# A change to a kernel

A Trainium2 kernel in raw Bass. Each change is traced through the code before it is run; then its result is given, and at the end why.

## The inputs

From the reference program:

~~~python
kernel_name = 'mk_flamingo_gated_d1_seqx_r8_e6acc1'
~~~

The reference program's inputs, by name, type and shape:

~~~text
x: float32 [16, 56, 128]
ctx_1024: float32 [16, 1500, 128]
mask_BxS2_bf1: bool [16, 1500]
g_xattn: float32 [1]
g_ffn: float32 [1]
L0_xattn_ln1_s: float32 [128]
L0_xattn_ln1_b: float32 [128]
L0_xattn_lnc_s: float32 [128]
L0_xattn_lnc_b: float32 [128]
L0_xattn_Wq: float32 [128, 1024]
L0_xattn_Wkv: float32 [128, 2048]
L0_xattn_null_kv: float32 [2, 64]
L0_xattn_Wo: float32 [1024, 128]
L0_xattn_lno_s: float32 [128]
L0_xattn_lno_b: float32 [128]
L0_ffn_wr: float32 [128, 8]
L0_ffn_br: float32 [8]
L0_ffn_w1: float32 [8, 128, 512]
L0_ffn_b1: float32 [8, 512]
L0_ffn_w2: float32 [8, 512, 128]
L0_ffn_b2: float32 [8, 128]
~~~

## The kernel

This version passes the check below. Parts that the changes do not touch are left out, as marked.

~~~python
import concourse.bass as bass
from concourse import mybir
from contextlib import ExitStack
def gated_cross_attention_moe_kernel(nc, x, ctx, mask, cols, rows, Wq, Wkv, Wo, wr, w1, b1, w2, b2,
                                     ident_f32, ident_f16, before, ramps, out):
    fp32, fp16 = mybir.dt.float32, mybir.dt.float16
    ALU = mybir.AluOpType
    ACT = mybir.ActivationFunctionType
    AX = mybir.AxisListType.X
    B, NQ, D = x.shape
    NKEY = ctx.shape[1]
    INNER = Wq.shape[1]
    H = 16
    DH = INNER // H
    NP = H // 2
    E, _, F = w1.shape
    FC = F // 128
# ... lines 18 to 25 left out
    TT = 2 * NQ
    NT = B // 2
    NTOK = B * NQ
    GT = NT // 2
    ND = NT - 1
    TL = ND - 1
    NU = (ND * TT + E * (TT - 1)) // TT
    NS = NU * TT
# ... lines 34 to 49 left out
    with es:
        def sb(name, shape, dt=fp32):
            return es.enter_context(nc.sbuf_tensor(name, shape, dt))
        def sem(name):
            return es.enter_context(nc.semaphore(name))
# ... lines 55 to 75 left out
        Gh = sb("Gh", [D, H, D], fp16)
        Gl = sb("Gl", [D, H, D], fp16)
# ... lines 78 to 88 left out
        mneg = sb("mneg", [128, RT], fp16)
# ... lines 90 to 95 left out
        ysl = raw_f[:, 0:NU * D].rearrange("p (j d) -> p j d", d=D)
        yg = raw_f[:, NU * D:(NU + ND) * D].rearrange("p (t d) -> p t d", d=D)
        idf = sb("idf", [128, 128])
        idh = sb("idh", [128, 128], fp16)
        T = sb("T", [D, D])
# ... lines 101 to 113 left out
        xsT = early[:, 0:NS].bitcast(fp16).rearrange("p (a n) -> p a n", a=2)
# ... lines 115 to 120 left out
        xn = sb("xn", [TT, NT, D])
        st8 = sb("st8", [TT, NT, 6])
        mu8 = sb("mu8", [TT, NT])
        rs8 = sb("rs8", [TT, NT])
# ... lines 125 to 132 stand in the diff
        b2t = sb("b2t", [64, D], fp16)
        b2hl = sb("b2hl", [TT, D], fp16)
        tri = sb("tri", [TT, TT], fp16)
        ones = sb("ones", [TT, TT], fp16)
        ramp_s = sb("ramp_s", [TT, NU + 1])
        jrow, prow = ramp_s[:, 0:NU], ramp_s[:, NU:NU + 1]
        sel_e = sb("sel_e", [TT, E, TT], fp16)
        sgate = sb("sgate", [TT, D])
        bgate = sb("bgate", [TT, D])
        sc7 = sb("sc7", [TT, ND])
        eqm = sb("eqm", [TT, ND, E])
        erow = sb("erow", [TT, E])
        esel = sb("esel", [TT, ND])
        oneh = sb("oneh", [TT, NT, E], fp16)
        pick = sb("pick", [TT, E])
# ... lines 148 to 151 left out
        slot_f = sb("slot_f", [TT, ND])
        slot_i = sb("slot_i", [TT, ND], mybir.dt.int32)
        cmp = sb("cmp", [TT, NU, E])
        ej = sb("ej", [TT, NU])
        ej_i = sb("ej_i", [1, NU], mybir.dt.int32)
        st1 = sb("st1", [TT, 6])
        mv = sb("mv", [TT, 4, 2])
        rr = sb("rr", [TT, 4])
        acc = T[0:TT, :]
        wst = sb("wst", [D, 2, F])
# ... lines 162 to 174 stand in the diff
        A = es.enter_context(nc.psum_tensor("A", [128, 2, 512], fp32))
        X = es.enter_context(nc.psum_tensor("X", [128, 2, 512], fp32))
        ld_x = sem("ld_x")
        ld_wq = sem("ld_wq")
# ... lines 179 to 227 left out
        a_copied = sem("a_copied")
        a2_copied = sem("a2_copied")
# ... lines 230 to 259 left out
        xhl_done = sem("xhl_done")
# ... lines 261 to 268 left out
        div_done = sem("div_done")
# ... lines 270 to 274 left out
        sel_done = sem("sel_done")
        xs_clear = sem("xs_clear")
        xs_out = sem("xs_out")
        xs_in = sem("xs_in")
# ... lines 279 to 284 stand in the diff
        ye_ready = sem("ye_ready")
        ev_done = sem("ev_done")
        comb_done = sem("comb_done")
        fin_done = sem("fin_done")
        class Chain:
            def __init__(self, s, wait_ge):
                self.sem, self.wait_ge, self.base, self.n = s, wait_ge, 0, 0
# ... lines 292 to 297 left out
        def waiter(eng, gate):
            def wait_ge(s, value):
                eng.wait_ge(s, value)
                if not isinstance(value, int):
                    eng.sem_inc(gate, 1)
# ... lines 303 to 309 stand in the diff
                        prev=b >= 0, wexp=(b >= 0 and b % 2 == 0 and b <= B - 4) or b == B - 3,
                        wload=(b >= 0 and b % 2 == 1 and b < B - 4) or b == B - 4,
                        clear=b == B - 4, residual=b == B - 3, tokens=b == B - 2, dispatch=b == B - 1)
# ... lines 313 to 316 left out
        def iterate(eng, body, last):
            for b in (-1, 0, 1):
                body(b, b % 2, flags(b))
            with eng.Fori(2, last - 1, 2) as i:
                body(i, 0, STEADY[0])
                body(i + 1, 1, STEADY[1])
# ... lines 323 to 329 stand in the diff
        def _(sp):
            sp.dma_start(x_s[:, :, :], x_v).then_inc(ld_x, 16)
            sp.dma_start(Wq_s, Wq).then_inc(ld_wq, 16)
            def first_context(p):
                sp.dma_start(raw[0:SPREAD, p], ctx_v[p, 0:SPREAD]).then_inc(ld_ctx[p], 16)
                sp.dma_start(raw[SPREAD:CK, p], ctx_v[p, SPREAD:CK]).then_inc(ld_tail[p], 16)
            first_context(0)
            sp.dma_start(Wkv_s[:, 0:INNER], Wkv[:, 0:INNER]).then_inc(ld_wk, 16)
            sp.dma_start(Wkv_s[:, INNER:2 * INNER], Wkv[:, INNER:2 * INNER]).then_inc(ld_wv, 16)
            first_context(1)
            sp.dma_start(Wo_s[:, :, :], Wo.rearrange("(t p) n -> p t n", p=128)).then_inc(ld_wo, 16)
            with nc.allow_non_contiguous_dma("the mask's 12-byte runs"):
                sp.dma_start(mask_s[:, 1:B, :], mask[1:B].rearrange("b (p c) -> p b c", c=NC)).then_inc(ld_m, 16)
            wait_ge = waiter(sp, sp_gate)
            def load_expert(b):
                e2 = 0 if isinstance(b, int) and b < 0 else 2 * (E - 1) if isinstance(b, int) and b == B - 4 else b + 1
                if not (isinstance(e2, int) and e2 == 0):
                    wait_ge(wsplit, e2)
                def part(v, rows):
                    flat = v.rearrange("e p f -> (e p f)") if len(v.shape) == 3 else v.rearrange("e f -> (e f)")
                    size = int(v.shape[-1]) * (int(v.shape[1]) if len(v.shape) == 3 else 1)
                    at = e2 * (size // 2)
                    return flat[at:at + rows] if isinstance(at, int) else flat[bass.ds(at, rows)]
                sp.dma_start(wst[:, 0, :], part(w1, D * F).rearrange("(d f) -> d f", f=F)).then_inc(ld_we, 16)
                sp.dma_start(wst[:, 1, :].rearrange("p (f d) -> p f d", d=D),
                             part(w2, F * D).rearrange("(f p d) -> p f d", p=128, d=D)).then_inc(ld_we, 16)
                sp.dma_start(w0[:, :], part(w1, F).unsqueeze(0).partition_broadcast(128)).then_inc(ld_we, 16)
                sp.dma_start(b1st[0:1, :], part(b1, F).unsqueeze(0)).then_inc(ld_we, 16)
            def move_null(n, p):
                wait_ge(null_done, 2 * n + 2)
                sp.dma_start(mx4[:, p, 3, :], nullrow[0:1, :].rearrange("o (r t) -> o r t", t=RT)).then_inc(null_in, 16)
            def turn(p, half, parts=(0, 1)):
                cs = slice(0, ZC) if half == 0 else slice(ZC, NC)
                for i in parts:
                    z, zT, landed = ((z_hi, zTh, zth_in), (z_lo, zTl, ztl_in))[i]
                    sp.dma_start_transpose(zT[:, p, cs, :],
                                           z[:, p, cs, :].rearrange("p c d -> p (c d)")).then_inc(landed[p][half], 16)
            def body(b, p, f):
                if f["tail"]:
                    wait_ge(a_copied, b)
                    wait_ge(a2_copied, b)
                    if f["b_ge2"]:
                        wait_ge(tot_done, b - 1)
                    sp.dma_start(S7[:, :], Af[0:1, :].rearrange("o (r t) -> o r t", t=RT)).then_inc(s7_in, 16)
                if f["load"]:
                    wait_ge(zc_done, b + 2)
                    wait_ge(stats_done, b + 2)
                    sp.dma_start(raw[:, 1 - p], ctx_v[b + 3]).then_inc(ld_ctx[1 - p], 16)
# ... lines 378 to 380 left out
                if f["tail"]:
                    wait_ge(r_done, b)
                    sp.dma_start(r_dram[0, :].rearrange("(r t) -> r t", t=RT), R7[:, :]).then_inc(r_out, 16)
# ... lines 384 to 386 left out
                    sp.dma_start(Rb[:, :], r_dram[0:1, :].partition_broadcast(128)).then_inc(rb_in, 16)
# ... lines 388 to 395 left out
                if f["clear"]:
                    sp.wait_ge(fold_done, 1)
                    sp.dma_start(xs_dram.rearrange("(j p) d -> p j d", p=TT),
                                 xhl[:, 0, :, :].rearrange("p a d -> p (a d)").unsqueeze(1)
                                 .broadcast_to([TT, NU, 2 * D])).then_inc(xs_clear, 16)
                if f["wload"]:
                    load_expert(b)
            sp.wait_ge(split1h_done, 1)
            turn(0, 0, (0,))
            sp.wait_ge(split1_done, 1)
            turn(0, 0, (1,))
            sp.wait_ge(split2_done, 1)
            turn(0, 1)
            sp.dma_start(rows_s[:, :], rows.partition_broadcast(TT)).then_inc(ld_f, 16)
            for dst, src in ((wr_s[:, :], wr), (wr0[:, :], wr[0:1, :].partition_broadcast(128)),
                             (b2f[0:E, :], b2), (b2f[32:32 + E, :], b2), (tri[:, :], before),
                             (ramp_s[:, :], ramps)):
                sp.dma_start(dst, src).then_inc(ld_f, 16)
            load_expert(-1)
            move_null(0, 0)
            iterate(sp, body, B - 4)
            b = B
            sp.wait_ge(xs_out, 16 * ND)
            sp.dma_start_transpose(xsT, xs_dram[:, :]).then_inc(xs_in, 16)
# ... lines 420 to 426 stand in the diff
            sp.wait_ge(fin_done, 2)
            sp.dma_start(out_v[:, ND:NT, :], xn[:, ND:NT, :]).then_inc(out_done, 16)
            sp.wait_ge(out_done, 32)
        @block.gpsimd
        def _(pool):
            wait_ge = waiter(pool, pool_gate)
            ch = Chain(pool_step, wait_ge)
            def ln_small(s, m, r, t1, t2, eps, done=None, gain=1.0):
                n = m.shape[1]
                ch.link(pool.tensor_tensor(t1, s[:, :, 1], s[:, :, 4], ALU.add))
                ch.link(pool.tensor_scalar(m, t1, 0.5, 0.0, ALU.mult, ALU.add))
                ch.link(pool.tensor_tensor(t1, s[:, :, 1], s[:, :, 4], ALU.subtract))
                ch.link(pool.tensor_tensor(t2, t1, t1, ALU.mult))
                ch.link(pool.tensor_scalar(t1, t2, D / 4.0, float(D) * eps, ALU.mult, ALU.add))
                ch.link(pool.tensor_tensor(t2, s[:, :, 2], s[:, :, 5], ALU.add))
                ch.link(pool.tensor_tensor(t2, t1, t2, ALU.add))
                ch.link(pool.tensor_scalar(t1, t2, gain / D, 0.0, ALU.mult, ALU.add))
# ... lines 444 to 449 left out
            def centre(p):
                ins = pool.tensor_tensor(zf[:, :, :], raw[:, p], wide(mu[:, :]), ALU.subtract)
# ... lines 452 to 455 left out
            def split(n, p, c0, done, hi_done=None):
                c1 = NC if c0 else ZC
                cols = mcol[:, n, c0:c1] if isinstance(n, int) else \
                    mcol[:, :, :].rearrange("p b c -> p (b c)")[:, bass.ds(n * NC + c0, c1 - c0)]
                ch.link(pool.tensor_copy(zh[:, p, c0:c1, 0], cols))
                hi, lo, z = zh[:, p, c0:c1, 1:D], zl[:, p, c0:c1, 1:D], zf[:, c0:c1, 1:D]
                ins = pool.tensor_scalar(hi, z, 1.0, 0.0, ALU.mult, ALU.add)
# ... lines 463 to 467 left out
                pool.tensor_tensor(lo, z, hi, ALU.subtract).then_inc(done, 1)
            def normalise(u):
                ch.link(pool.tensor_tensor(An[:, :, :], Af[:, :].rearrange("d (h n) -> d h n", n=NQ),
                                           Rb[:, :].rearrange("d (h n) -> d h n", n=NQ), ALU.mult))
                ch.link(pool.tensor_scalar(Anh[:, :, u, :], An[:, :, :], 1.0, 0.0, ALU.mult, ALU.add))
                pool.tensor_tensor(Anl[:, :, u, :], An[:, :, :], Anh[:, :, u, :], ALU.subtract).then_inc(an_done, 1)
            def total(n, p):
# ... lines 475 to 478 left out
                pool.tensor_tensor(tot7[:, :], S7[:, :], P07[:, p, :], ALU.add).then_inc(tot_done, 1)
            def null_exponent(n, p):
# ... lines 481 to 483 left out
                pool.tensor_tensor(t7[:, :], mneg[:, :], mx4[:, p, 3, :], ALU.add).then_inc(t7_done, 1)
            def split_expert(b):
                e2 = 2 * (E - 1) if isinstance(b, int) and b == B - 3 else b
# ... lines 487 to 493 stand in the diff
                ch.link(pool.tensor_copy(hi, w))
                pool.tensor_tensor(lo, w, hi, ALU.subtract).then_inc(wsplit, 2)
            ch.link(pool.memset(mhalf[:, :], -0.5))
# ... lines 497 to 512 left out
            e1, e2 = 1e-5, 1e-6
            ln_tiles(0, e1 * e2 / (1 + e2), 0, NT, 1 + e2)
            pool.wait_ge(c0_var, 1)
            pool.tensor_tensor(rs[:, :], tmp1[:, :], mhalf[0:CK, 0:NC], ALU.pow).then_inc(c0_rs, 1)
            def halves(i, cs):
                pool.wait_ge(xt_copied, i + 1)
                ch.link(pool.tensor_scalar(xTh[:, cs], xT[:, cs], 1.0, 0.0, ALU.mult, ALU.add))
                pool.tensor_tensor(xTl[:, cs], xT[:, cs], xTh[:, cs], ALU.subtract).then_inc(xhl_done, 1)
            halves(0, slice(0, GT * TT))
            halves(1, slice(GT * TT, NTOK))
# ... lines 523 to 572 left out
            def root(k):
                pool.wait_ge(mom_done, k + 1)
                pool.tensor_tensor(rr[:, k:k + 1], mv[:, k, 1:2], mhalf[0:TT, 0:1], ALU.pow).then_inc(root_done, 1)
            def null_row():
                pool.wait_ge(slot_done, B)
                pool.tensor_tensor(nullrow[:, :], nullrow[:, :], qh[0:1, 1, :], ALU.add).then_inc(nrow_done, 1)
# ... lines 579 to 582 left out
            def residual():
# ... lines 584 to 588 left out
                pool.tensor_tensor(x_s[:, ts, :], x_s[:, ts, :], y, ALU.add).then_inc(x1_done, 1)
            def tokens():
# ... lines 591 to 599 left out
                pool.tensor_tensor(xhl[:, ts, 1, :], v, xhl[:, ts, 0, :], ALU.subtract).then_inc(tok_split, 1)
# ... lines 601 to 607 left out
            def constants():
                pool.wait_ge(ld_f, 16 * 7)
                pool.wait_ge(tanh_done, 1)
                ch.link(pool.memset(b2hl[:, :], 0.0))
                for r0 in (0, 32):
                    ch.link(pool.tensor_scalar(b2f[r0:r0 + E, :], b2f[r0:r0 + E, :], W_SCALE, 0.0, ALU.mult, ALU.add))
                ch.link(pool.tensor_scalar(b2hl[0:E, :], b2f[0:E, :], 1.0, 0.0, ALU.mult, ALU.add))
                ch.link(pool.tensor_scalar(b2t[32:32 + E, :], b2f[32:32 + E, :], 1.0, 0.0, ALU.mult, ALU.add))
                ch.link(pool.tensor_tensor(b2hl[32:32 + E, :], b2f[32:32 + E, :], b2t[32:32 + E, :], ALU.subtract))
                ch.link(pool.tensor_tensor(wr_s[:, :], wr_s[:, :], wr0[:, :], ALU.subtract))
# ... lines 618 to 622 left out
                ch.link(pool.memset(oneh[:, ND, :], 0.0))
# ... lines 624 to 626 left out
                pool.tensor_tensor(x_s[:, :, :], x_s[:, :, :], along(bgate[:, :], NT), ALU.add).then_inc(fold_done, 1)
# ... lines 628 to 632 left out
            ch.link(pool.tensor_scalar(Mh[:, :, :], M[:, :, :], 1.0, 0.0, ALU.mult, ALU.add))
            pool.tensor_tensor(Ml[:, :, :], M[:, :, :], Mh[:, :, :], ALU.subtract).then_inc(m_split, 1)
# ... lines 635 to 641 left out
                body(i, 0, STEADY[0])
                assert ch.n == PER + SPLIT_STEPS
                body(i + 1, 1, STEADY[1])
                assert ch.n == PER2
# ... lines 646 to 653 stand in the diff
                    out=yg[:, t, :], out_offset=None, in_=ys_dram[:, :],
                    in_offset=bass.IndirectOffsetOnAxis(ap=slot_i[:, t:t + 1], axis=0)).then_inc(yg_in, 16)
        @block.scalar
        def _(act):
# ... lines 658 to 662 left out
            def weights_copy(s):
                dst = (WqT, WkT, WvT)[s // 2]
                act.wait_ge(wt_ready, s + 1)
                act.activation(dst[:, 4 * (s % 2):4 * (s % 2) + 4, :].rearrange("p t d -> p (t d)"),
                               X[:, s % 2, :], ACT.Copy,
# ... lines 668 to 675 left out
            xt_copy(0, A[:, 0], 0, GT, ln1_s, ln1_b)
            xt_copy(1, A[:, 1], GT, NT, ln1_s, ln1_b)
            for s in range(4):
                h0 = 8 * (s // 2) + s % 2
                act.wait_ge(g_ready, s + 1)
                act.activation(Gh[:, h0:h0 + 7:2, :], S[:, s, :].rearrange("p (t d) -> p t d", d=D),
# ... lines 682 to 684 left out
            def scores_of(c):
                return S[0:CK, 2 * (c % 2):2 * (c % 2) + 2, 0:HR]
# ... lines 687 to 720 left out
            def body(b, p, f):
                nb, np_ = b + 1, 1 - p
                for c in range(NC):
# ... lines 724 to 739 left out
                    if c == 10 and not f["main"]:
                        act.wait_ge(nv_ready, 1)
                        act.activation(NVb[:, :], A[0:TT, 0, 0:D], ACT.Copy).then_inc(m_copied, 1)
# ... lines 743 to 748 left out
                    if f["tokens"] and c == 10:
                        xt_copy(2, X[:, 1], 0, GT, 1.0, 0.0)
                        xt_copy(3, X[:, 0], GT, ND, 1.0, 0.0)
# ... lines 752 to 754 left out
            def shifts(nb, np_):
                act.wait_ge(mt_ready, nb + 1)
                act.activation(qh[0:1, np_, :].rearrange("o (r t) -> o r t", t=RT),
                               X[0:1, :, :].rearrange("o a r -> o (a r)")[:, 0:R]
# ... lines 759 to 762 left out
            def a_copy(b, b_ge1):
# ... lines 764 to 766 left out
                act.activation(Af[:, 0:HR], A[:, 0, 0:HR], ACT.Copy).then_inc(a_copied, 1)
            for j in range(2):
                query_hi(0, 0, j, S[:, 2 + j, 0:HR])
            for j in range(2):
                null_scores(j, S[0:1, 2 + j, 0:HR])
# ... lines 772 to 778 left out
            with act.Fori(2, B - 3, 2) as i:
                body(i, 0, STEADY[0])
                body(i + 1, 1, STEADY[1])
            body(B - 2, 0, flags(B - 2))
# ... lines 783 to 790 stand in the diff
                    act.wait_ge(ye_ready, u - 3)
                act.activation(gh[:, u % 4, 0:FC * TT], s, ACT.Copy).then_inc(gh_done, 1)
            def an_hi(a):
                hs = slice(a * H // 2, (a + 1) * H // 2)
                act.wait_ge(div_done, a + 1)
                act.activation(Anh[:, hs, 1, :], An[:, hs, :], ACT.Copy).then_inc(anh_done, 1)
            for u in range(NU):
                hidden(u)
# ... lines 799 to 805 stand in the diff
            for u in range(NU, NU + E):
                hidden(u)
        @block.vector
        def _(dve):
# ... lines 810 to 819 left out
            def apply_norm(i, dst, src, n, done):
                dve.wait_ge(x8_small, i + 1)
                ch.link(dve.tensor_tensor(dst, src, wide8(mu8[:, 0:n], n), ALU.subtract))
                ins = dve.tensor_tensor(dst, dst, wide8(rs8[:, 0:n], n), ALU.mult)
                ch.link(ins) if done is None else ins.then_inc(done, 1)
            def build_t():
# ... lines 826 to 829 left out
                ch.link(dve.tensor_scalar(T[0:1, :], T[0:1, :], 0.0, lnc_s[0:1, :], ALU.mult, ALU.subtract))
                ch.link(dve.tensor_copy(T[:, 0:1], lnc_b))
                dve.tensor_copy(nvrep[:, :], nv_c.broadcast_to([128, TT])).then_inc(t_ready, 1)
            def mask_columns(bs, landed):
                dve.wait_ge(landed, 16)
                ch.link(dve.tensor_copy(maskf[:, bs, :], mask_s[:, bs, :]))
                ch.link(dve.tensor_scalar(mbias[:, bs, :], maskf[:, bs, :], 1.0, MASK_BIAS, ALU.subtract, ALU.mult))
                ch.link(dve.tensor_scalar(mbias[:, bs, :], mbias[:, bs, :], SHIFT - 2.0, None, ALU.add))
                dve.tensor_scalar(mcol[:, bs, :], maskf[:, bs, :], 1.0 - MASKED, MASKED, ALU.mult,
                                  ALU.add).then_inc(mask_ready, 1)
            def g_low(s):
                h0 = 8 * (s // 2) + s % 2
                dve.wait_ge(ghi_done, s + 1)
                dve.tensor_tensor(Gl[:, h0:h0 + 7:2, :], S[:, s, :].rearrange("p (t d) -> p t d", d=D),
                                  Gh[:, h0:h0 + 7:2, :], ALU.subtract).then_inc(glo_done, 1)
# ... lines 845 to 861 left out
            dve.tensor_scalar(WkT[:, :, 0], WkT[:, :, 0], -1.0, nk_c, ALU.mult, ALU.add).then_inc(fold_k, 1)
            dve.tensor_tensor(zf[:, :, :], raw[:, 0], wide12(mu[:, :]), ALU.subtract).then_inc(zc_done, 1)
# ... lines 864 to 874 left out
            dve.tensor_tensor(zl[:, 0, 0:ZC, 1:D], zf[:, 0:ZC, 1:D], zh[:, 0, 0:ZC, 1:D],
                              ALU.subtract).then_inc(split1_done, 1)
            def moments(k, src, eps):
                ch.link(dve.bn_stats(st1[:, :], src))
                ch.link(dve.bn_aggr(mv[:, k, :], st1[:, :]))
                dve.tensor_scalar(mv[:, k, 1:2], mv[:, k, 1:2], eps, None, ALU.add).then_inc(mom_done, 1)
# ... lines 881 to 914 left out
            def units():
# ... lines 916 to 920 left out
                dve.tensor_scalar(selw[:, :, :], ej[:, :].unsqueeze(2).broadcast_to([TT, NU, TT]), prow, None,
                                  ALU.is_equal).then_inc(sel_done, 1)
            def sub(b, c):
                k = c % PB
                dve.wait_ge(hi_done, NC * b + c + 1)
                dve.tensor_tensor(Pl[:, k, :].rearrange("p (a r) -> p a r", a=2),
                                  S[0:CK, 2 * (c % 2):2 * (c % 2) + 2, 0:HR],
                                  Ph[:, k, :].rearrange("p (a r) -> p a r", a=2), ALU.subtract).then_inc(lo_done, 1)
# ... lines 929 to 931 left out
            def take_y(b, bank):
# ... lines 933 to 936 left out
                dve.scalar_tensor_tensor(v, X[0:TT, bank, 0:D], 1.0 / W_SCALE, NVb[:, :], ALU.mult,
                                         ALU.add).then_inc(y_done, 2)
# ... lines 939 to 944 left out
            def low_half(n, p, j, banks):
                dve.scalar_tensor_tensor(ql[:, p, j * HR:(j + 1) * HR], banks[:, j, 0:HR], rowmask[:, 0:1],
                                         qh[:, p, j * HR:(j + 1) * HR], ALU.mult,
                                         ALU.subtract).then_inc(qlo_done, 1)
# ... lines 949 to 953 left out
            def a_copy(b, b_ge1):
# ... lines 955 to 957 left out
                dve.tensor_copy(Af[:, :].rearrange("d (a r) -> d a r", a=2), A[:, :, 0:HR]).then_inc(a_copied, 1)
            def a_half(b, b_ge1):
# ... lines 960 to 962 left out
                dve.tensor_copy(Af[:, HR:R], A[:, 1, 0:HR]).then_inc(a2_copied, 1)
# ... lines 964 to 971 left out
            def reduce(nb, np_, j):
                dve.wait_ge(mx_ready, NMX * nb + j + 1)
                dve.reduce_max(mx4[:, np_].rearrange("q k t -> q (k t)")[:, j:j + 1], X[:, j % 2, 0:KB],
                               AX).then_inc(mx_red, 1)
            def first(c, p, f):
                return 1 if c == 0 and p == 0 and f["b_ge2"] else 0
            def body(b, p, f):
                nb, np_ = b + 1, 1 - p
                for c in range(NC):
# ... lines 981 to 1025 left out
                    if f["tokens"] and c == 10:
# ... lines 1027 to 1029 left out
                        dve.tensor_tensor(xhl[:, TL, 1, :], xn[:, TL, :], xhl[:, TL, 0, :],
                                          ALU.subtract).then_inc(tok_split, 1)
                    if f["tokens"] and c == 2:
                        dve.wait_ge(fold_done, 1)
                        dve.tensor_scalar(sel_e[:, :, :], jrow[:, 0:E].unsqueeze(2).broadcast_to([TT, E, TT]), prow,
                                          None, ALU.is_equal).then_inc(sel_done, 1)
                    if f["dispatch"] and c == 3:
                        units()
                    if c == 0 and not f["main"]:
                        dve.wait_ge(ld_ctx[1], 16)
                        dve.wait_ge(ld_tail[1], 16)
                        mask_columns(slice(1, B), ld_m)
# ... lines 1042 to 1047 left out
            dve.tensor_scalar(WvT[:, :, 0], WvT[:, :, 0], nv_c, None, ALU.subtract).then_inc(fold_v, 1)
            queries(0, 0, 0, S[:, 2:4, :], early=True)
            queries(0, 0, 1, S[:, 2:4, :], early=True)
# ... lines 1051 to 1056 left out
                assert ch.n == PER
                body(i + 1, 1, STEADY[1])
                assert ch.n == 2 * PER
            ch.base, ch.n = 0, n0 + (B - 6) * PER
# ... lines 1061 to 1087 stand in the diff
                                         ALU.add).then_inc(fin_done, 1)
            def divide(a):
                dve.wait_ge(rb_ready, a + 1)
                hs = slice(a * H // 2, (a + 1) * H // 2)
                af, r = (v[:, a * HR:(a + 1) * HR].rearrange("d (h n) -> d h n", n=NQ) for v in (Af, X_flat))
                dve.tensor_tensor(An[:, hs, :], af, r, ALU.mult).then_inc(div_done, 1)
            def an_lo(a):
                hs = slice(a * H // 2, (a + 1) * H // 2)
                dve.wait_ge(anh_done, a + 1)
# ... lines 1097 to 1103 stand in the diff
                    dve.reciprocal(R7[:, :], X[:, 1, 400:400 + RT]).then_inc(r_done, 1)
                if u == 1:
                    divide(0)
                    divide(1)
# ... lines 1108 to 1138 stand in the diff
            finish(yg[:, :, :], 0, ND)
            combine(E - 1)
            dve.wait_ge(comb_done, E)
            finish(acc[:, :].unsqueeze(1), ND, NT)
        @block.tensor
        def _(pe):
            mm = pe.matmul
            pe.wait_ge(ld_idf, 16)
            pe.wait_ge(ld_wq, 16)
            def turn_weights(s):
# ... lines 1149 to 1155 left out
                for i in range(4):
                    t = 4 * (s % 2) + i
                    o = X[:, s % 2, i * D:(i + 1) * D]
                    if s < 2:
                        ins = pe.transpose(o, Wq_s[:, t * 128:(t + 1) * 128], idf[:, :])
                    else:
                        w0 = (s // 2 - 1) * INNER + t * 128
                        ins = mm(o, Wkv_s[:, w0:w0 + 128], T[:, :], start=True, stop=True)
# ... lines 1164 to 1166 left out
            def head_product(s, i, lhs, rhs, bank):
                h = 8 * (s // 2) + s % 2 + 2 * i
                r0 = DH * (h % 2)
                return mm(bank[:, i * D:(i + 1) * D], lhs[r0:r0 + DH, h // 2, :], rhs[r0:r0 + DH, h // 2, :],
                          start=True, stop=True)
            def transpose_tokens(i, t0, t1, bank):
                pe.wait_ge(xt_in, i + 1)
                for t in range(t0, t1):
                    ins = pe.transpose(bank[:, (t - t0) * TT:(t - t0 + 1) * TT], xn[:, t, :], idf[0:TT, 0:TT])
# ... lines 1176 to 1217 left out
            def pv(b, c, p, b_ge1, half):
                if c == 0 and half == 0:
                    if b_ge1:
                        pe.wait_ge(a_copied, b)
                        pe.wait_ge(a2_copied, b)
# ... lines 1223 to 1237 left out
            def queries(n, p, j, n_ge1, banks=X):
                if n_ge1 and j == 0:
                    pe.wait_ge(slot_done, n)
                xh, xl = (v[:, n * NQ:(n + 1) * NQ] if isinstance(n, int) else v[:, bass.ds(n * NQ, NQ)]
# ... lines 1242 to 1319 left out
            def route(i, t0, t1):
                pe.wait_ge(fold_done, 1)
                pe.wait_ge(xt_copied, i)
                for t in range(t0, t1):
                    ins = mm(X[0:TT, 1, 256 + (t - t0) * E:256 + (t - t0 + 1) * E], xT[:, t * TT:(t + 1) * TT],
                             wr_s[:, :], start=True, stop=True)
                ins.then_inc(sc_ready, 1)
            def ranks():
                rank = X[0:TT, 0, 0:NT * E].rearrange("p (t e) -> p t e", e=E)
                pe.wait_ge(y_done, B - 2)
                pe.wait_ge(oneh_done, 1)
                mm(rank, tri[:, :], oneh[:, :, :], start=True, stop=False)
                for t in range(ND):
                    ins = mm(rank[:, t + 1:NT, :], ones[:, :],
                             oneh[:, t:t + 1, :].broadcast_to([TT, ND - t, E]), start=False, stop=(t == ND - 1))
                ins.then_inc(rank_ready, 1)
            def totals():
                pe.wait_ge(prow_done, 1)
                pe.wait_ge(a_copied, B)
                pe.wait_ge(a2_copied, B)
                pe.wait_ge(slot_ready, 1)
                for t in range(RT):
                    o, cs = X[:, 1, 400 + t:401 + t], slice(t * 128, (t + 1) * 128)
                    mm(o, Af[0:1, cs], onef[:, 0:1], start=True, stop=False)
                    ins = mm(o, nullrow[0:1, cs], onef[:, 0:1], start=False, stop=True)
                ins.then_inc(tot_ready, 1)
            def shares():
                pe.wait_ge(r_done, B)
                for t in range(RT):
                    ins = mm(X_flat[:, t * 128:(t + 1) * 128], R7[:, t:t + 1].broadcast_to([128, 128]), idf[:, :],
# ... lines 1350 to 1399 stand in the diff
            queries(0, 0, 0, False, S[:, 2:4, :])
            queries(0, 0, 1, False, S[:, 2:4, :])
            pe.wait_ge(fold_v, 1)
# ... lines 1403 to 1409 left out
            regs = [pe.alloc_register(f"expert{j}") for j in range(NU)]
            pe.load(regs, ej_i[0:1, :])
            at = [pe.snap(r, min_val=0, max_val=E - 1) * (2 * F) for r in regs]
            pe.wait_ge(xs_in, 16)
            pe.wait_ge(wsplit, 2 * E)
            up(0, at[0])
# ... lines 1416 to 1438 stand in the diff
    import concourse.bacc as _bacc
    from concourse import mybir as _mybir
    from concourse.bass_utils import run_bass_kernel_spmd as _run
# ... lines 1442 to 1468 left out
~~~

## The check

Each version is built for the chip and then run in the instruction-level simulator with its race detector on. The run must end, and the outputs must be finite and agree with the reference within bounds. A version can fail by a data race, a semaphore race, a deadlock, NaN or inf, wrong values, a read of memory that it has not written, or a refusal by the build. The simulator fills memory that was never written with NaN and refuses most reads of bytes that still belong to an earlier tile.

## Change 1, to the kernel above

~~~diff
--- before.py
+++ after.py
@@ -125,8 +125,8 @@
         t81 = sb("t81", [TT, NT])
         t82 = sb("t82", [TT, NT])
         xT = sb("xT", [D, NTOK])
-        xTh = sb("xTh", [D, NTOK], fp16)
-        xTl = sb("xTl", [D, NTOK], fp16)
+        xTa = sb("xTa", [D, 2, NTOK], fp16)
+        xTh, xTl = xTa[:, 0], xTa[:, 1]
         wr_s = sb("wr_s", [D, E])
         wr0 = sb("wr0", [D, E])
         b2f = sb("b2f", [64, D])
@@ -162,13 +162,15 @@
         w0 = sb("w0", [D, F])
         b1st = sb("b1st", [1, F])
         onef = sb("onef", [1, 128])
-        wh = sb("wh", [128, E, 2, F], fp16)
-        wl = sb("wl", [128, E, 2, F], fp16)
+        wa = sb("wa", [128, 2, E, 2, F], fp16)
+        wh, wl = wa[:, 0], wa[:, 1]
         gate_w = sb("gate_w", [TT, 1])
         def halfs(v):
             return v[:, :, :].rearrange("p t d -> p (t d)").bitcast(fp16)
         gh = halfs(WqT).rearrange("p (k n) -> p k n", k=4)
         gl = halfs(WkT).rearrange("p (k n) -> p k n", k=4)
+        hs = [v[:, :, :].rearrange("p h d -> p (h d)").bitcast(fp32)[:, i * FC * TT:(i + 1) * FC * TT]
+              for v in (Gh, Gl) for i in range(2)]
         selw = halfs(WvT)[0:TT, 0:NU * TT].rearrange("p (j n) -> p j n", n=TT)
         xhl = halfs(Wo_s)[0:TT, 0:ND * 2 * D].rearrange("p (t a d) -> p t a d", a=2, d=D)
         S = es.enter_context(nc.psum_tensor("S", [128, 4, 512], fp32))
@@ -279,6 +281,7 @@
         ys_out = sem("ys_out")
         yg_in = sem("yg_in")
         h_ready = sem("h_ready")
+        hs_done = sem("hs_done")
         gf_done = sem("gf_done")
         gh_done = sem("gh_done")
         gl_done = sem("gl_done")
@@ -303,7 +306,7 @@
             return wait_ge
         def ahead(b, c):
             return (b, c + 2) if c + 2 < NC else (b + 1, c + 2 - NC)
-        U_Y, U_TOK = 3, 7
+        U_Y, U_TOK = 3, 6
         def flags(b):
             return dict(main=b >= 0, prep=b + 1 < B, znext=b + 2 < B, load=b + 3 < B,
                         tail=b >= 1, b_ge2=b >= 2, y=b >= 2 and b % 2 == 0, t0y=b >= 3 and b % 2 == 1,
@@ -323,7 +326,7 @@
             for b in range(last, B):
                 body(b, b % 2, flags(b))
         X_flat = X[:, :, :].rearrange("p a n -> p (a n)")
-        Y_BANKS = (A[0:TT, 0, :], A[0:TT, 1, :], X[0:TT, 0, :], A[0:TT, 0, :])
+        Y_BANKS = (A[0:TT, 0, :], A[0:TT, 1, :], X[0:TT, 0, :])
         Y_LAST = (A[0:TT, 1, 0:D], X[0:TT, 0, 0:D])
         block = es.enter_context(nc.Block())
         @block.sync
@@ -420,7 +423,7 @@
             ys_v = ys_dram.rearrange("(j p) d -> p j d", p=TT)
             for g in range(4):
                 js = slice(4 * g, min(4 * g + 4, NU))
-                sp.wait_ge(ev_done, g + 1)
+                sp.wait_ge(ev_done, min(2 * g + 2, NU // 2))
                 sp.dma_start(ys_v[:, js, :], ysl[:, js, :]).then_inc(ys_out, 16)
             sp.wait_ge(fin_done, 1)
             sp.dma_start(out_v[:, 0:ND, :], xn[:, 0:ND, :]).then_inc(out_done, 16)
@@ -487,7 +490,7 @@
                 wait_ge(ld_we, 32 * e2 + 64)
                 w = wst[:, :, :].rearrange("p a f -> p (a f)")
                 hi, lo = (v[:, e2 // 2].rearrange("p a f -> p (a f)") if isinstance(e2, int) else
-                          v[:, :, :, :].rearrange("p e a f -> p (e a f)")[:, bass.ds(e2 * F, 2 * F)] for v in (wh, wl))
+                          v.rearrange("p e a f -> p (e a f)")[:, bass.ds(e2 * F, 2 * F)] for v in (wh, wl))
                 ch.link(pool.tensor_tensor(w[:, 0:F], w[:, 0:F], w0[:, :], ALU.subtract))
                 ch.link(pool.tensor_copy(w[0:1, 0:F], b1st[0:1, :]))
                 ch.link(pool.tensor_scalar(w, w, W_SCALE, 0.0, ALU.mult, ALU.add))
@@ -646,8 +649,16 @@
             ch.base, ch.n = 0, n0 + (B - 6) // 2 * PER2
             for b in range(B - 4, B):
                 body(b, b % 2, flags(b))
-            root(2)
-            root(3)
+            def low(u):
+                pool.wait_ge(gh_done, u + 1)
+                if u >= 4:
+                    pool.wait_ge(ye_ready, u - 3)
+                pool.tensor_tensor(gl[:, u % 4, 0:FC * TT], hs[u % 4], gh[:, u % 4, 0:FC * TT],
+                                   ALU.subtract).then_inc(gl_done, 1)
+            for u in range(NU):
+                low(u)
+                if u in (U_Y + 3, U_Y + 4):
+                    root(u - U_Y - 1)
             pool.wait_ge(ys_out, 16 * 4)
             for t in range(ND):
                 pool.indirect_dma_start(
@@ -783,8 +794,8 @@
             body(B - 1, 1, flags(B - 1))
             a_copy(B - 1, True)
             def hidden(u):
-                s, n = S[:, u % 4, 0:FC * TT], u + 1
-                act.wait_ge(h_ready, n)
+                s, n = hs[u % 4] if u < NU else S[:, (u - NU) % 4, 0:FC * TT], u + 1
+                act.wait_ge(hs_done, n) if u < NU else act.wait_ge(h_ready, n)
                 act.activation(s, s, ACT.Gelu, scale=1.0 / W_SCALE).then_inc(gf_done, 1)
                 act.wait_ge(gf_done, n)
                 if u >= 4:
@@ -799,7 +810,7 @@
                 if u == 2:
                     an_hi(0)
                     an_hi(1)
-                if u == U_TOK + 2:
+                if u == U_TOK + 3:
                     act.wait_ge(xt_ready, 5)
                     act.activation(xTh[:, ND * TT:NTOK], X[:, 1, 0:TT], ACT.Copy).then_inc(x7_done, 1)
                     xt_copy(4, X[:, 1], ND, NT, 1.0, 0.0)
@@ -1061,27 +1072,30 @@
             for b in range(B - 4, B):
                 body(b, b % 2, flags(b))
             a_half(B - 1, True)
+            def whole(u):
+                halves = S[:, 2 * (u % 2):2 * (u % 2) + 2, 0:FC * TT].rearrange("p b (f a n) -> p b f n a", f=2, a=2)
+                dve.wait_ge(h_ready, u + 1)
+                if u >= 4:
+                    dve.wait_ge(gl_done, u - 3)
+                dve.tensor_reduce(hs[u % 4].rearrange("p (b f n) -> p b f n", b=2, f=2), halves, AX,
+                                  ALU.add).then_inc(hs_done, 1)
             def low(u):
                 dve.wait_ge(gh_done, u + 1)
-                if u >= 4:
-                    dve.wait_ge(ye_ready, u - 3)
-                dve.tensor_tensor(gl[:, u % 4, 0:FC * TT], S[:, u % 4, 0:FC * TT], gh[:, u % 4, 0:FC * TT],
+                dve.wait_ge(ye_ready, u - 3)
+                dve.tensor_tensor(gl[:, u % 4, 0:FC * TT], S[:, (u - NU) % 4, 0:FC * TT], gh[:, u % 4, 0:FC * TT],
                                   ALU.subtract).then_inc(gl_done, 1)
             def empty(g):
-                n = min(4, NU - 4 * g)
-                bank = Y_BANKS[g]
-                dve.wait_ge(ye_ready, 4 * g + n)
-                dve.tensor_copy(ysl[:, 4 * g:4 * g + n, :].rearrange("p j d -> p (j d)"),
-                                bank[:, 0:n * D]).then_inc(ev_done, 1)
+                y = Y_BANKS[g % 3].rearrange("p (u a d) -> p u d a", a=2, d=D)
+                dve.wait_ge(ye_ready, 2 * g + 2)
+                dve.tensor_reduce(ysl[:, 2 * g:2 * g + 2, :], y, AX, ALU.add).then_inc(ev_done, 1)
             def combine(e):
                 dve.wait_ge(ye_ready, NU + e + 1)
-                y = Y_LAST[e % 2]
                 if e == 0:
                     dve.wait_ge(oneh_done, 2)
-                    ins = dve.tensor_scalar(acc[:, :], y, pick[:, 0:1], None, ALU.mult)
+                    ins = dve.tensor_scalar(acc[:, :], Y_LAST[0], pick[:, 0:1], None, ALU.mult)
                 else:
                     dve.wait_ge(comb_done, e)
-                    ins = dve.scalar_tensor_tensor(acc[:, :], y, pick[:, e:e + 1], acc[:, :], ALU.mult, ALU.add)
+                    ins = dve.scalar_tensor_tensor(acc[:, :], Y_LAST[e % 2], pick[:, e:e + 1], acc[:, :], ALU.mult, ALU.add)
                 ins.then_inc(comb_done, 1)
             def finish(v, t0, t1):
                 dve.scalar_tensor_tensor(xn[:, t0:t1, :], v, gate_w[:, 0:1], x_s[:, t0:t1, :], ALU.mult,
@@ -1097,7 +1111,7 @@
                 ins = dve.tensor_tensor(Anl[:, hs, 1, :], An[:, hs, :], Anh[:, hs, 1, :], ALU.subtract)
                 ch.link(ins) if a == 0 else ins.then_inc(an_done, 1)
             for u in range(NU):
-                low(u)
+                whole(u)
                 if u == 0:
                     dve.wait_ge(a_copied, B)
                     dve.wait_ge(tot_ready, 1)
@@ -1108,31 +1122,30 @@
                 if u == 2:
                     an_lo(0)
                     an_lo(1)
-                if u == U_Y + 2:
+                if u == U_Y + 3:
                     take_y(B, 1)
                     dve.wait_ge(y_done, B)
                     moments(2, y_s[:, ND, :], 1e-6)
-                    empty(0)
-                if u == U_Y + 3:
+                if u == U_Y + 4:
                     residual(2, ND)
                     moments(3, x_s[:, ND, :], 1e-5)
-                if u == U_Y + 4:
+                if u == U_Y + 5:
                     token(3, ND)
-                if u == 9:
-                    empty(1)
-                if u == U_TOK + 3:
+                if u == U_TOK + 4:
                     dve.wait_ge(x7_done, 1)
                     dve.wait_ge(xt_copied, 5)
                     dve.tensor_tensor(xTl[:, ND * TT:NTOK], X[:, 1, 0:TT], xTh[:, ND * TT:NTOK],
                                       ALU.subtract).then_inc(xhl_done, 1)
-            empty(2)
-            empty(3)
-            for u in range(NU, NU + E):
-                low(u)
-                if u == NU:
+                if u >= 5 and u % 2 == 1:
+                    empty((u - 5) // 2)
+            empty(NU // 2 - 2)
+            for e in range(E):
+                low(NU + e)
+                if e == 0:
+                    empty(NU // 2 - 1)
                     route(1, 1, pick[:, :].unsqueeze(1))
-                if u >= NU + 2:
-                    combine(u - NU - 2)
+                if e >= 2:
+                    combine(e - 2)
             combine(E - 2)
             dve.wait_ge(yg_in, 16 * ND)
             dve.wait_ge(gate_done, 1)
@@ -1350,50 +1363,66 @@
                              start=True, stop=True)
                     if t in (3, RT - 1):
                         ins.then_inc(rb_ready, 1)
-            wh_v, wl_v = (v[:, :, :, :].rearrange("p e a f -> p (e a f)") for v in (wh, wl))
+            wa_v = wa[:, :, :, :, :].rearrange("p h e a f -> p h (e a f)")
             def up(u, at):
-                if u < 4:
+                if u < 2:
                     pe.wait_ge(lo_done, NC * B)
                 else:
-                    pe.wait_ge(gl_done, u - 3)
-                if u < NU:
-                    xh, xl = (xsT[:, i, u * TT:(u + 1) * TT] for i in range(2))
+                    pe.wait_ge(hs_done, u - 1)
+                x2 = xsT[:, :, u * TT:(u + 1) * TT]
+                for f in range(FC):
+                    o = S[:, 2 * (u % 2) + f // 2, (f % 2) * 2 * TT:(f % 2 + 1) * 2 * TT]
+                    ws = bass.ds(at + f * 128, 128)
+                    mm(o, wa_v[:, 0, ws], x2, start=True, stop=False)
+                    ins = mm(o[:, 0:TT], wa_v[:, 1, ws], x2[:, 0, :], start=False, stop=True)
+                ins.then_inc(h_ready, 1)
+            def up_last(e):
+                if e < 4:
+                    pe.wait_ge(hs_done, NU - 1 + e // 2)
                 else:
-                    xh, xl = (v[:, ND * TT:NTOK] for v in (xTh, xTl))
+                    pe.wait_ge(gl_done, NU + e - 3)
+                xh, xl = (v[:, ND * TT:NTOK] for v in (xTh, xTl))
                 for f in range(FC):
-                    o = S[:, u % 4, f * TT:(f + 1) * TT]
-                    ws = bass.ds(at + f * 128, 128)
-                    mm(o, wh_v[:, ws], xh, start=True, stop=False)
-                    mm(o, wh_v[:, ws], xl, start=False, stop=False)
-                    ins = mm(o, wl_v[:, ws], xh, start=False, stop=True)
+                    o = S[:, e % 4, f * TT:(f + 1) * TT]
+                    ws = slice(f * 128, (f + 1) * 128)
+                    mm(o, wa[:, 0, e, 0, ws], xh, start=True, stop=False)
+                    mm(o, wa[:, 0, e, 0, ws], xl, start=False, stop=False)
+                    ins = mm(o, wa[:, 1, e, 0, ws], xh, start=False, stop=True)
                 ins.then_inc(h_ready, 1)
+            def down_last(e):
+                y = Y_LAST[e % 2]
+                if e < 2:
+                    pe.wait_ge(ev_done, e + 5)
+                else:
+                    pe.wait_ge(comb_done, e - 1)
+                pe.wait_ge(gl_done, NU + e + 1)
+                mm(y, sel_e[:, e, :], b2hl[:, :], start=True, stop=False)
+                for f in range(FC):
+                    u, gs, ws = (NU + e) % 4, slice(f * TT, (f + 1) * TT), slice(f * D, (f + 1) * D)
+                    mm(y, gh[:, u, gs], wa[:, 0, e, 1, ws], start=False, stop=False)
+                    mm(y, gh[:, u, gs], wa[:, 1, e, 1, ws], start=False, stop=False)
+                    ins = mm(y, gl[:, u, gs], wa[:, 0, e, 1, ws], start=False, stop=(f == FC - 1))
+                ins.then_inc(ye_ready, 1)
             def down(u, at):
-                if u < NU:
-                    y = Y_BANKS[u // 4]
-                    y = y[:, (u % 4) * D:(u % 4 + 1) * D]
-                    sel = selw[:, u, :]
-                    if u == 0:
-                        pe.wait_ge(sel_done, 2)
-                        pe.wait_ge(a_copied, B)
-                        pe.wait_ge(a2_copied, B)
-                    if u == 8:
-                        pe.wait_ge(div_done, 2)
-                    if u == 12:
-                        pe.wait_ge(ev_done, 1)
-                else:
-                    e = u - NU
-                    y, sel = Y_LAST[e % 2], sel_e[:, e, :]
-                    if e < 2:
-                        pe.wait_ge(ev_done, e + 2)
-                    else:
-                        pe.wait_ge(comb_done, e - 1)
+                g = u // 2
+                y, sel = Y_BANKS[g % 3][:, (u % 2) * 2 * D:(u % 2 + 1) * 2 * D], selw[:, u, :]
+                if u == 0:
+                    pe.wait_ge(sel_done, 2)
+                    pe.wait_ge(a_copied, B)
+                    pe.wait_ge(a2_copied, B)
+                if u == 4:
+                    pe.wait_ge(div_done, 2)
+                if u >= 6 and u % 2 == 0:
+                    pe.wait_ge(ev_done, g - 2)
                 pe.wait_ge(gl_done, u + 1)
-                mm(y, sel, b2hl[:, :], start=True, stop=False)
                 for f in range(FC):
                     gs, ws = slice(f * TT, (f + 1) * TT), bass.ds(at + F + f * D, D)
-                    mm(y, gh[:, u % 4, gs], wh_v[:, ws], start=False, stop=False)
-                    mm(y, gh[:, u % 4, gs], wl_v[:, ws], start=False, stop=False)
-                    ins = mm(y, gl[:, u % 4, gs], wh_v[:, ws], start=False, stop=(f == FC - 1))
+                    if f == FC - 1:
+                        mm(y[:, 0:D], sel, b2hl[:, :], start=False, stop=False)
+                        mm(y[:, 0:D], gl[:, u % 4, gs], wa_v[:, 0, ws], start=False, stop=False)
+                    ins = mm(y, gh[:, u % 4, gs], wa_v[:, :, ws], start=(f == 0), stop=(f == FC - 1))
+                    if f < FC - 1:
+                        mm(y[:, 0:D], gl[:, u % 4, gs], wa_v[:, 0, ws], start=False, stop=False)
                 ins.then_inc(ye_ready, 1)
             pe.wait_ge(xhl_done, 2)
             pe.wait_ge(glo_done, 4)
@@ -1416,23 +1445,25 @@
             totals()
             up(1, at[1])
             shares()
+            up(2, at[2])
             for u in range(NU):
-                if u + 2 < NU:
-                    up(u + 2, at[u + 2])
+                if u + 3 < NU:
+                    up(u + 3, at[u + 3])
+                elif u + 3 < NU + 2:
+                    if u + 3 == NU:
+                        pe.wait_ge(xhl_done, 3)
+                    up_last(u + 3 - NU)
                 down(u, at[u])
                 if u == U_Y:
                     project(B, 1)
                 if u == U_TOK:
                     pe.wait_ge(y_done, B)
                     transpose_tokens(3, ND, NT, X[:, 1])
-            pe.wait_ge(xhl_done, 3)
-            up(NU, 0)
-            up(NU + 1, 2 * F)
             route(5, ND, NT)
             for e in range(E):
                 if e + 2 < E:
-                    up(NU + e + 2, (e + 2) * 2 * F)
-                down(NU + e, e * 2 * F)
+                    up_last(e + 2)
+                down_last(e)
 _INS = ['Wq', 'Wkv', 'Wo', 'wr', 'w1', 'b1', 'w2', 'b2']
 def kernel(**inputs):
     import numpy as _np
~~~

### Trace

1. Hunks in order.
- `xTh`, `xTl` become halves of `xTa`. `wh`, `wl` become halves of `wa`. `hs` is four fp32 views over `Gh`, `Gl`.
- New semaphore `hs_done`. `U_TOK` goes 7 to 6. `Y_BANKS` has three banks: A0, A1, X0.
- Sync: the `ev_done` thresholds.
- Pool: `split_expert` views, and a new `low(u)` for u < NU with `root(2)` and `root(3)` moved inside its loop. It increments `gl_done`.
- ACT: `hidden` reads `hs` for u < NU. The token step moves to u = 9.
- DVE: new `whole(u)` (S to `hs`), `low` only for the last tile, `empty` by pairs, reordered side work.
- PE: `up`, `up_last`, `down`, `down_last`, and a lookahead of three.

2. Sizes. `4*D` columns fill a bank, so D = 128. `halves` splits `FC*TT` as f=2, a=2, n per bank. The numbers TT = 112, FC = 4, B = 16, ND = 7, E = 8 fit: NU = (784 + 888)//112 = 14. They also fit `ev_done, e + 5`: the last group on A1 is 4 (count 5) and on X0 is 5 (count 6). These follow from the printed lines that set the shapes and from the input shapes.

3. `hs`. `Gh` holds 16*128 fp16, which is 1024 fp32 columns; two slices of 448 fit. Could a query still read `Gh` when `whole(0)` writes it? `whole(0)` waits `h_ready` 1, from `up(0)` on PE after all queries, and the PE page states that matmuls complete in program order. Closed by `dve.wait_ge(h_ready, u + 1)`. Inner `hs = slice(...)` names are local to their functions.

4. `up` arithmetic. The first matmul gives wh·xh in columns 0:112 and wh·xl in 112:224; the second adds wl·xh to 0:112. The reduce over `a` adds both halves. The f = 1 start clears written-bits of f = 0's bank, but f = 0 is complete and bits, not data, are cleared (the Trainium skill's PSUM page). The input has four free dims (b, f, n, a), which matches a four-dim pattern per partition.

5. S ring. `up(2)` waits `hs_done` 1, meaning `whole(0)` read banks 0, 1. `up(13)` waits 12, so `whole(11)` is finished. `up_last(0)` and `(1)` wait 13, from `whole(12)`, banks 0, 1. `up_last(2)` and `(3)` wait 14, from `whole(13)`, banks 2, 3. `up_last(4)` waits `gl_done` 15, meant as DVE `low(14)` on bank 0. Counts agree.

6. `down` arithmetic. f = 0 starts both halves with gh·wh and gh·wl; gl·wh goes to 0:D four times and the bias once. The u-odd start clears bits over its finished neighbour only. `empty` sums `a`. Values are right.

7. Y ring. `down(6)` waits `ev_done` 1, `down(8)` 2, `down(10)` 3, `down(12)` 4. DVE gives them at u = 5, 7, 9, 11, which need `ye_ready` 2, 4, 6, 8. `down(4)`, first on X0, waits `div_done` 2. Sync thresholds 2, 4, 6, 7 cover slots 4, 8, 12, 14. These hold.

8. Deadlock? PE projects after `down(3)`; DVE takes it at u = 6; Pool `root(2)` follows `low(6)`, which needs `gh_done` 7, so `whole(6)`, and `ye_ready` 3. `residual` at DVE u = 7, `root(3)` after Pool `low(7)`, `token` at u = 8. `whole(8)` needs `up(8)`, issued at PE u = 5, before the PE stop after `down(6)`. ACT's copy at u = 9 needs `hs_done` 10 from `whole(9)`, which needs `up(9)`, issued at PE u = 6 before that stop. DVE's u = 10 step follows. No cycle shows.

9. `hs`, `gh` and `gl` rings. `whole(4)` waits `gl_done` 1, which is Pool `low(0)`, the last reader of `hs[0]`. `gh` and `gl` slots wait `ye_ready, u - 3`. At this depth only Pool has incremented `gl_done`, so the count names one instruction.

10. `gl_done` now has two incrementing engines: Pool for u = 0..13 and DVE for u = 14 onward. PE waits `gl_done, u + 1` in `down(13)`, value 14. Can DVE's `low(14)` increment arrive before Pool's `low(13)`? DVE waits before it are:
- `empty(5)`: `ye_ready` 12, so `down(11)`, so `gl_done` 12.
- `low(14)`: `gh_done` 15 and `ye_ready` 11.
Neither names Pool `low(13)`.

11. Does `gh_done` 15 imply it through ACT? `hidden(14)` waits `h_ready` 15, its own `gf_done` and `ye_ready` 11. `h_ready` 15 is `up_last(0)`, issued at PE u = 11 before `down(11)`. ACT never waits `gl_done`. `hidden(14)` works in S bank 0, so it need not wait for `hs` either. Pool `low(13)` waits only `gh_done` 14 and `ye_ready` 10 and may still be running.

12. Does another DVE wait close it? `whole(13)` waits `gl_done` 10. `empty(6)`, with `ye_ready` 14, would imply Pool's fourteenth increment, but it stands after the call: `low(NU + e)` and then `if e == 0: empty(NU // 2 - 1)`. So Pool 13 increments plus DVE one reach 14, and `pe.wait_ge(gl_done, 14)` passes while Pool writes `gl[:, 1]`. `down(13)` would then read that slot, a data race behind the same counting fault. Even `down(12)`'s wait of 13 is open by this path, since only `gl_done` 12 is forced.

13. Remaining places. Later waits, `gl_done` 15 and up, follow `down(13)` in PE order and inherit the mixture. `xhl_done` also mixes Pool and DVE, but `up` began after `xhl_done` 2 and the DVE increment comes far behind it. Pool operands in `low` are all SBUF. Whether matmul takes a 2-D output with a 3-D moving operand of the same size is not shown by the printed lines; nothing printed forbids it.

14. Weighing. Arithmetic, banks and other rings hold. The definite gap is `gl_done`: increments from Pool `low(13)` (and `low(12)`) and DVE `low(14)` are unordered, and PE's waits in between can be met by either. By usual timing Pool comes first and values would be right, but a detector working from order rather than time should report the semaphore. The forecast is a semaphore race, with a data race on `gl` as its shadow.

Verdict before the run: it fails with a semaphore race (chance of passing: 17 in 100).

### Result

The version failed with a semaphore race.

~~~text
SemaphoreRace: DVE (I-3097) increments semaphore 216:gl_done from 14 to 15 and is not ordered after PE (I-7155)'s wait for it >= 13, which can be met by Pool (I-1167) (incremented it to 13) and also by this update: on hardware the wait may pass after either.
~~~

## Trying a fix

Steps 10 and 12 found it: DVE's update of `gl_done` is `low(14)`, PE's wait for 13 is `down(12)`, Pool's update is `low(12)`. Calling `empty(NU // 2 - 1)` first supplies the missing order through `ye_ready` 14 and needs no second semaphore.

~~~diff
--- before.py
+++ after.py
@@ -1140,8 +1140,8 @@
                     empty((u - 5) // 2)
             empty(NU // 2 - 2)
+            empty(NU // 2 - 1)
             for e in range(E):
                 low(NU + e)
                 if e == 0:
-                    empty(NU // 2 - 1)
                     route(1, 1, pick[:, :].unsqueeze(1))
                 if e >= 2:
~~~

`empty(6)` waits for `ye_ready` 14, so `down(13)` and both PE waits, for 13 and 14, precede DVE's first `gl_done` increment. Nothing up to `down(13)` needs `low(14)`: it needs `ev_done` 4 and Pool's fourteen increments, so no cycle appears. Later increments are all DVE's. The `ev_done` counts stay 6 and 7. What remains is a different fault that this race hid, in the last expert loop or in the values. Chance of passing: 83 in 100.

The patched version passed the check.

The run confirms that the reordered `empty(NU // 2 - 1)` closes the race and that no later fault stops the check; the patched version was not run on a chip. The patch cures the fault. It gives up an overlap: DVE's `low(14)` can no longer run beside `down(13)`. The printed lines show no other place to mend.

## Why change 1 failed

An increment that a wait does not count is safe when it is ordered after the wait, or after the increments that the wait counted. DVE's first increment was ordered after neither PE's wait for 13 nor Pool's `low(12)`. Before the change DVE ran every `low` in order, so each count named one unit. The Trainium skill's architecture page says engines run independently and synchronise only through semaphores. On a chip a slow Pool could therefore let `down(12)` read `gl[:, 0]` before it is written; that bad schedule was not run.

The trace in hindsight. The forecast was right and the cause matches. Steps 10 to 12 decided it. One remark in step 1 is false and did not matter: ACT's token step does not move to u = 9. It was there before, at `U_TOK + 2` with `U_TOK` 7, and stays there at `U_TOK + 3` with `U_TOK` 6. Recounted: `gh_done` 15, `ye_ready` 11 and 12, the slot 13 % 4 = 1, and the ring values 12, 13 and 14 on `hs_done` all hold. Step 12 led with PE's wait for 14 and added the wait for 13; the message names the latter. Step 2 worked out the shapes, and the message's 14 to 15 agrees with NU = 14. Step 13's doubt about the matmul's output shape is settled for the build and simulator by the patched version, which keeps those matmuls.

To carry over. When part of a loop's work moves to another engine but keeps its semaphore, check at the handover that the second engine's first increment is ordered after every wait meant for the first engine's last ones, or after the increments that those waits count.
